# A change to a kernel

A Trainium2 kernel in Tile for eight cores. Each change is traced through the code before it is run; then its result is given, and at the end why.

## The inputs

From the reference program:

~~~python
kernel_name = 'mk_seq_postln_d1_jaxref_r8_65ff3b'
~~~

The reference program's inputs, by name, type and shape, before any split over the cores:

~~~text
L0_attn_hidden_states: bfloat16 [2, 1024, 128]
L0_attn_Wq: bfloat16 [128, 128]
L0_attn_bq: bfloat16 [128]
L0_attn_Wk: bfloat16 [128, 128]
L0_attn_bk: bfloat16 [128]
L0_attn_Wv: bfloat16 [128, 128]
L0_attn_bv: bfloat16 [128]
L0_ffn_ln1_g: bfloat16 [128]
L0_ffn_ln1_b: bfloat16 [128]
L0_ffn_ln2_g: bfloat16 [128]
L0_ffn_ln2_b: bfloat16 [128]
L0_ffn_wq: bfloat16 [128, 128]
L0_ffn_bq: bfloat16 [128]
L0_ffn_wk: bfloat16 [128, 128]
L0_ffn_bk: bfloat16 [128]
L0_ffn_wv: bfloat16 [128, 128]
L0_ffn_bv: bfloat16 [128]
L0_ffn_wo: bfloat16 [128, 128]
L0_ffn_bo: bfloat16 [128]
L0_ffn_gate_w: bfloat16 [128, 8]
L0_ffn_gate_b: bfloat16 [8]
L0_ffn_w1: bfloat16 [8, 128, 512]
L0_ffn_b1: bfloat16 [8, 512]
L0_ffn_w2: bfloat16 [8, 512, 128]
L0_ffn_b2: bfloat16 [8, 128]
~~~

## The kernel

This version passes the check below. Parts that the changes do not touch are left out, as marked.

~~~python
import contextlib
import math
import concourse.bass as bass
from concourse import mybir
BF = mybir.dt.bfloat16
F16 = mybir.dt.float16
F32 = mybir.dt.float32
I32 = mybir.dt.int32
U32 = mybir.dt.uint32
ACT = mybir.ActivationFunctionType
OP = mybir.AluOpType
AX = mybir.AxisListType
ENG = mybir.EngineType
EPS = 1e-5
SCALE = 1.0 / math.sqrt(8.0)
SHIFT2 = 50.0
FW = (130, 128)
ROWS, COVER = 2, 2
ACT_E = ((5, 6, 7), (1, 2, 4, 6, 7))
SUM_LO, SUM_HI = 1e-26, 1e30
GOOD = 8.0 * 128 * 64
def input_shard_spec():
    return {"L0_attn_hidden_states": ("core_a", None, None)}
def redo_with_row_max(tc, ins, out, w, j4, b4):
# ... lines 25 to 32 left out
    ):
        f32 = lambda shape, name: cp.tile(shape, F32, name="r_" + name)
        tmp = lambda shape, name: wp.tile(shape, F32, tag=name, name="r_" + name)
        mm = lambda: psM.tile([128, 512], F32, tag="m", name="r_m")
        every = f32([128, 8, 256], "every")
        mine = f32([128, 256], "mine")
        fin_all = cp.tile([128, 8, 256], BF, name="r_finall")
        fin = cp.tile([128, 256], BF, name="r_fin")
# ... lines 41 to 74 left out
        WT = cp.tile([128, 3, 128], BF, name="r_WT")
        XT = cp.tile([128, 1024], BF, name="r_XT")
        KT, V, Qm = f32([128, 1024], "KT"), f32([128, 8, 128], "V"), f32([128, 2, 16, 128], "Qm")
        pt = psT.tile([128, 2048], BF, tag="t", name="r_t")
# ... lines 79 to 83 left out
        pt = psT.tile([128, 2048], BF, tag="t", name="r_t")
# ... lines 85 to 87 left out
        def queries(t, wq, bias, src):
            p = mm()
            nc.tensor.matmul(p[:, 0:128], wq, src, start=True, stop=True)
            q = tmp([128, 128], "q")
            nc.vector.tensor_scalar(q[:], p[:, 0:128], bias, None, op0=OP.add)
            for h in range(16):
                nc.vector.tensor_scalar(Qm[:, t, h, :], q[:], hm[:, h : h + 1], None, op0=OP.mult)
        def attend(t, mask):
            o = tmp([128, 128], "o")
            for h in range(16):
                s = psS.tile([128, 1024], F32, tag="s", name="r_s")
# ... lines 99 to 117 left out
                ptr = psT.tile([128, 1024], F32, tag="t", name="r_tf")
# ... lines 119 to 132 left out
        def normalise(dst, y):
            st, mv, rs = tmp([128, 6], "st"), tmp([128, 2], "mv"), tmp([128, 1], "rs")
            nc.vector.bn_stats(st[:], y)
            nc.vector.bn_aggr(mv[:], st[:])
            nc.scalar.activation(rs[:], mv[:, 1:2], ACT.Ln, bias=eps[:])
            nc.scalar.activation(rs[:], rs[:], ACT.Exp, scale=-0.5)
            nc.vector.tensor_scalar(dst, y, mv[:, 0:1], rs[:], op0=OP.subtract, op1=OP.mult)
        def transposed(src):
            p = mm()
            nc.tensor.transpose(p[:, 0:128], src, idf[:])
            return p
        res = cp.tile([128, 2, 128], BF, name="r_res")
# ... lines 145 to 177 left out
        ) as cc:
# ... lines 179 to 205 left out
            for t in range(2):
# ... lines 207 to 223 left out
                ix = wp.tile([128, 8], U32, tag="ix", name="r_ix")
# ... lines 225 to 266 left out
def kernel(tc, ins, outs):
    out = outs[0]
    with tc.sbuf_pool(name="const", bufs=1) as cp:
        flag, kept = main_pass(tc, ins, out, cp)
        with tc.If(flag):
            redo_with_row_max(tc, ins, out, kept, kept["j4"], kept["b4"])
def main_pass(tc, ins, out, cp):
    nc = tc.nc
    A = lambda n: ins["L0_attn_" + n]
    Fn = lambda n: ins["L0_ffn_" + n]
    x2 = A("hidden_states")[0, :, :]
    AD = F16
# ... lines 279 to 284 left out
    ):
        spool = contextlib.ExitStack()
        psS = spool.enter_context(tc.psum_pool(name="psS", bufs=2))
        every = [cp.tile([128, 8, 128], AD, name=f"every{t}") for t in range(2)]
        fin_all = [cp.tile([128, 8, FW[t]], BF, name=f"fin{t}") for t in range(2)]
        mine = [cp.tile([128, 128], AD, name=f"mine{t}") for t in range(2)]
        fin = [cp.tile([128, FW[t]], BF, name=f"fmine{t}") for t in range(2)]
        xg = cp.tile([128, 8, 128], BF, name="xg")
        xsrc = x2.rearrange("(p c) f -> p c f", c=8)
        wqkv = cp.tile([128, 3, 128], BF, name="wqkv")
        colb = cp.tile([128, 9], BF, name="colb")
        col = lambda i, ap: nc.sync.dma_start(out=colb[:, i : i + 1], in_=ap[:].unsqueeze(1))
        ident = cp.tile([128, 128], BF, name="ident")
# ... lines 298 to 308 left out
        hm = cp.tile([128, 16], AD, name="hm")
# ... lines 310 to 319 left out
        warm = cp.tile([128, 512], BF, name="warm")
        nc.vector.memset(warm[:], 0.0)
        pid = nc.partition_id()
        pw = psS.tile([128, 1024], F32, tag="S", name="pw")
        def keep_pe(k, tile=pw, n=512):
            for _ in range(k):
                nc.tensor.matmul(tile[:, 0:n], warm[:, 0:128], warm[:, 0:n], start=True, stop=True)
# ... lines 327 to 329 left out
        xb = cp.tile([128, 2, 128], BF, name="xb")
        nc.sync.dma_start(out=xb[:, 0, :], in_=x2[bass.ds(j4 * 192 + 128, 128), :])
        bvb = cp.tile([128, 128], BF, name="bvb")
# ... lines 333 to 342 left out
        w2x = cp.tile([128, 4, 128], BF, name="w2x")
# ... lines 344 to 350 left out
        bob = cp.tile([128, 128], BF, name="bob")
# ... lines 352 to 354 left out
        gw = cp.tile([128, 8], BF, name="gw")
        nc.sync.dma_start(out=gw[:], in_=Fn("gate_w")[:, :])
        gb = cp.tile([128, 8], BF, name="gb")
        nc.sync.dma_start(out=gb[:], in_=Fn("gate_b")[:].unsqueeze(0).broadcast_to([128, 8]))
        b2s = cp.tile([8, 128], BF, name="b2s")
        nc.sync.dma_start(out=b2s[:], in_=Fn("b2")[:, :])
        vt = cp.tile([32, 128], BF, name="vt")
        nc.sync.dma_start(out=vt[:], in_=Fn("b1").rearrange("e (c f) -> (e c) f", f=128))
        w1s = cp.tile([128, 8, 512], BF, name="w1s")
        w2s = cp.tile([128, 32, 128], BF, name="w2s")
        def load_experts():
            nc.vector.tensor_copy(w1s[:, 0, 0:1], mine[1][:, 0:1])
            nc.sync.dma_start(out=w1s[:], in_=Fn("w1").rearrange("e h f -> h e f"))
        def load_experts2():
            nc.vector.tensor_copy(w2s[:, 0, 0:1], every[0][:, 0, 0:1])
            nc.sync.dma_start(out=w2s[:], in_=Fn("w2").rearrange("e (c f) h -> f (e c) h", f=128))
        V1 = cp.tile([128, 12, 16, 9], BF, name="V1")
        V2 = cp.tile([128, 8, 16, 9], BF, name="V2")
# ... lines 373 to 375 left out
        hm4 = cp.tile([128, 4], F32, name="hm4")
        bqm = cp.tile([128, 4], F32, name="bqm")
        HM4 = cp.tile([128, 4, 128], AD, name="HM4")
        nc.vector.tensor_reduce(out=hm4[:], in_=hm[:].rearrange("p (r a) -> p a r", a=4), op=OP.add, axis=AX.X)
        nc.vector.tensor_copy(HM4[:], hm4[:].unsqueeze(2).broadcast_to([128, 4, 128]))
        VEC = cp.tile([128, 9], F32, name="VEC")
        nc.gpsimd.tensor_copy(VEC[:, 0:1], colb[:, 0:1])
        nc.gpsimd.tensor_tensor(out=bqm[:], in0=hm4[:], in1=colb[:, 0:1].broadcast_to([128, 4]), op=OP.mult)
        HM = cp.tile([128, 16, 128], AD, name="HM")
# ... lines 385 to 387 left out
        ones = cp.tile([128, 1], BF, name="ones")
        nc.gpsimd.memset(ones[:], 1.0)
        nc.gpsimd.memset(fin[0][:, 128:130], 0.0)
        iota = cp.tile([128, 8], U32, name="iota")
        nc.gpsimd.iota(iota[:], pattern=[[1, 8]], base=0, channel_multiplier=0)
        ident16 = cp.tile([128, 128], AD, name="ident16")
        nc.gpsimd.tensor_copy(ident16[:], ident[:])
        identf = cp.tile([128, 128], F32, name="identf")
        nc.gpsimd.tensor_copy(identf[:], ident[:])
        mhalf = cp.tile([128, 1], F32, name="mhalf")
        nc.gpsimd.memset(mhalf[:], -0.5)
        epst = cp.tile([128, 1], F32, name="epst")
        nc.gpsimd.memset(epst[:], EPS)
        WT = cp.tile([128, 3, 128], BF, name="WT")
        XT = cp.tile([128, 1088], BF, name="XT")
        KT = cp.tile([128, 1088], AD, name="KT")
        KC = cp.tile([128, 128], AD, name="KC")
        XY = cp.tile([128, 128], BF, name="XY")
        Qs = cp.tile([128, 256], AD, name="Qs")
        KW = cp.tile([128, 320], AD, name="KW")
        Qm4 = cp.tile([128, 4, 128], AD, name="Qm4")
        Qm = cp.tile([128, 2, 16, 128], AD, name="Qm")
        blk = lambda T: T[:, 64:1088].rearrange("p (b k) -> p b k", k=64)
        XTv = XT[:, 64:1088].rearrange("k (p c) -> k c p", c=8)
        pts = [
            psO.tile([128, 1024], BF, tag="O", name="pt0"),
            psO.tile([128, 1024], BF, tag="O", name="pt1"),
            psS.tile([128, 2048], BF, tag="S", name="pt2"),
            psM.tile([128, 1024], BF, tag="m", name="pt3"),
        ]
        ptw = psM.tile([128, 1024], BF, tag="m", name="ptw")
        def xtr(c):
            off = c % 2 * 128
            nc.tensor.transpose(pts[c // 2][:, off : off + 128], xg[:, c, :], ident[:])
        def unpack(g):
            copy = (nc.vector.tensor_copy, nc.scalar.copy)[g % 2]
            copy(XTv[:, 2 * g : 2 * g + 2, :], pts[g][:, 0:256].rearrange("k (c p) -> k c p", p=128))
        def wtr(i, tile, off):
            nc.tensor.transpose(tile[:, off : off + 128], wqkv[:, i, :], ident[:])
# ... lines 427 to 440 left out
        def mask_heads(dst, q, h0, h1):
            nc.vector.tensor_tensor(
                out=dst[:, h0:h1, :], in0=q.unsqueeze(1).broadcast_to([128, h1 - h0, 128]), in1=HM[:, h0:h1, :],
                op=OP.mult,
            )
        pkc = psM.tile([128, 512], F32, tag="m", name="pkc")
# ... lines 447 to 449 left out
        pqa = psO.tile([128, 512], F32, tag="O", name="pqa")
        nc.tensor.matmul(pqa[:, 0:128], WT[:, 0, :], qwin(128), start=True, stop=True)
        pq = psM.tile([128, 512], F32, tag="m", name="pq")
        nc.tensor.matmul(pq[:, 0:192], WT[:, 0, :], qwin(192), start=True, stop=True)
        pkw = psO.tile([128, 512], F32, tag="O", name="pkw")
# ... lines 455 to 471 left out
        ptv = psM.tile([128, 1024], BF, tag="m", name="ptwv")
# ... lines 473 to 476 left out
        def kfull(i):
            pk = psM.tile([128, 512], F32, tag="m", name="pkf")
            parts = (((256, 512),), ((768, 256), (128, 128)))[i]
            off = 0
            evac = []
            for lo, n in parts:
                nc.tensor.matmul(pk[:, off : off + n], WT[:, 1, :], XT[:, lo : lo + n], start=True, stop=True)
                evac.append((KT[:, lo : lo + n], pk[:, off : off + n]))
                off += n
            return lambda: [nc.vector.tensor_copy(*e) for e in evac]
        r4 = lambda ap: ap.rearrange("p (c h d) -> p c h d", h=16, d=8)
        win = lambda T, blk0: T[:, bass.ds(j4 * 192 + 128 + 64 * blk0, 128)]
        def key_cols(T, c):
            if c < 8:
                return T[:, c * 128 : c * 128 + 128]
            if c == 9:
                return XY[:]
            return win(T, {8: 1, 10: 3}[c])
        def vproj(chunks, s0, pool, tag):
            n = len(chunks)
            pv = pool.tile([128, 512], F32, tag=tag, name="pv")
            for i, c in enumerate(chunks):
                nc.tensor.matmul(pv[:, i * 128 : i * 128 + 128], key_cols(XT, c), WT[:, 2, :], start=True, stop=True)
            return pv
        def vA():
            pv = vproj([0, 8, 9], 0, psM, "m")
            nc.vector.tensor_copy(V1[:, 0, :, 0:8], pv[:, 0:128].rearrange("p (h d) -> p h d", d=8))
            nc.vector.tensor_copy(V1[:, 8:10, :, 0:8], r4(pv[:, 128:384]))
        def qB():
            pq = psM.tile([128, 512], F32, tag="m", name="pqg")
            for i, (lo, hi, st) in enumerate(((0, 16, 15), (1, 15, 13))):
                nc.tensor.matmul(
                    pq[:, i * 32 : i * 32 + 32], WT[:, 0, :],
                    blk(XT).rearrange("k b (p c) -> k b p c", c=4)[:, lo:hi:st, :, bass.ds(j4, 1)], start=True, stop=True,
                )
            nc.vector.tensor_scalar(Qs[:, 192:256], pq[:, 0:64], bq1, None, op0=OP.add)
            mask_heads(Qm[:, 1], Qs[:, 128:256], 0, 8)
            mask_heads(Qm[:, 1], Qs[:, 128:256], 8, 16)
        def vB(chunks):
            pv = vproj(chunks, 0, psM, "m")
            if chunks[-1] == 10:
                nc.vector.tensor_copy(V1[:, 10, :, 0:8], pv[:, 384:512].rearrange("p (h d) -> p h d", d=8))
                nc.gpsimd.tensor_copy(V1[64:128, 11, :, 0:8], V1[64:128, 8, :, 0:8])
                chunks = chunks[:-1]
            n = len(chunks)
            nc.vector.tensor_copy(V1[:, chunks[0] : chunks[0] + n, :, 0:8], r4(pv[:, 0 : n * 128]))
        xbv = cp.tile([128, 2, 128], F32, name="xbv")
        def resid():
            nc.gpsimd.tensor_tensor(
                out=xbv[:], in0=xb[:], in1=bvb[:].unsqueeze(1).broadcast_to([128, 2, 128]), op=OP.add
            )
        bvc = cp.tile([128, 128], BF, name="bvc")
        def vecs():
            nc.gpsimd.tensor_copy(VEC[:, 1:9], colb[:, 1:9])
            nc.gpsimd.tensor_copy(bvc[:], VEC[:, 8:9].broadcast_to([128, 128]))
        chk = cp.tile([128, 4, 16], F32, name="chk")
        def safe_count():
            cl = wp.tile([128, 4, 16], F32, tag="cl", name="cl")
            nc.gpsimd.tensor_scalar(cl[:], chk[:], SUM_LO, SUM_HI, op0=OP.max, op1=OP.min)
            nc.vector.tensor_tensor(out=cl[:], in0=cl[:], in1=chk[:], op=OP.is_equal)
            with nc.allow_low_precision("a count up to 64"):
                nc.vector.tensor_reduce(out=fin[0][:, 128:129], in_=cl[:], op=OP.add, axis=AX.XY)
        def all_safe():
            pc = psM.tile([128, 512], F32, tag="m", name="pc")
            nc.tensor.matmul(pc[0:1, 0:8], ones[:], fin_all[0][:, :, 128], start=True, stop=True)
            tot = cp.tile([1, 1], F32, name="tot")
            nc.vector.tensor_reduce(out=tot[:], in_=pc[0:1, 0:8], op=OP.add, axis=AX.X)
            bad = cp.tile([1, 1], I32, name="bad")
            nc.vector.tensor_scalar(bad[:], tot[:], GOOD, None, op0=OP.not_equal)
            return nc.values_load(bad[:], min_val=0, max_val=1, skip_runtime_bounds_check_because="a comparison result")
# ... lines 547 to 550 left out
        ) as cc:
            class Job:
                def __init__(self, pair, KQ, O, V, shift, fix, tot, sset):
                    self.pair, self.KQ, self.O, self.V = pair, KQ, O, V
                    self.shift, self.fix, self.tot, self.sset = shift, fix, tot, sset
                def S(self):
                    self.s = psS.tile([128, 1024], F32, tag="S", name="S")
# ... lines 558 to 578 left out
                def E(self):
                    self.p = pp.tile([128, 1024], BF, tag="P", name="P")
                    w = self.width
                    nc.scalar.activation(self.p[:, 0:w], self.s[:, 0:w], ACT.Exp, bias=self.shift, scale=SCALE)
                def F(self):
                    return any([self.fix(self.p, off, nq, vc, hs) for (off, nq, vc, q0, hs) in self.pieces])
# ... lines 585 to 628 left out
            def fixB(P, off, nq, vc, hs):
                if vc == 7:
                    v = P[:, off : off + 256].rearrange("p (h q) -> p h q", h=4)
                    nc.gpsimd.memset(v[:, :, 32:48], 0.0)
                return vc == 7
            def rstd(var, name, scale=None, act=False):
                rs = wp.tile([128, 1], F32, tag="rs" + name, name="rs")
# ... lines 636 to 639 left out
                ve = wp.tile([128, 1], F32, tag="ve" + name, name="ve")
# ... lines 641 to 646 left out
            def stats(y):
                st = wp.tile([128, 6], F32, tag="st", name="st")
                nc.vector.bn_stats(st[:], y)
                mv = wp.tile([128, 2], F32, tag="mv", name="mv")
                nc.vector.bn_aggr(mv[:], st[:])
                return mv[:, 0:1], mv[:, 1:2]
            def normed(O, k, dst):
                rec = wp.tile([128, 16], F32, tag="rec", name="rec")
                nc.vector.reciprocal(rec[:], O[:, 0:16, 8])
                nc.vector.tensor_tensor(
                    out=dst.rearrange("p (h d) -> p h d", d=8), in0=O[:, 0:16, 0:8],
                    in1=rec[:].unsqueeze(2).broadcast_to([128, 16, 8]), op=OP.mult,
                )
                nc.vector.tensor_copy(chk[:, k, :], O[:, 0:16, 8])
            og = cp.tile([128, 16, 9], F32, name="og")
            nc.gpsimd.memset(og[:], 0.0)
            def take_diag():
                for a in range(4):
                    nc.vector.tensor_copy(
                        og[64:96, a:16:4, :], OT["1", 1][32 * a : 32 * a + 32, 16 + a : 32 : 4, :]
                    )
            x1 = cp.tile([128, 2, 128], F32, name="x1")
            Q2m = cp.tile([128, 2, 16, 128], AD, name="Q2m")
            K2T = cp.tile([128, 2, 512], AD, name="K2T")
            class Fin1:
                def __init__(self, t):
                    self.t = t
                def a(self, O, spare=None):
                    t = self.t
                    self.y = y = wp.tile([128, 128], F32, tag="y", name="y")
                    if t == 1:
                        osum = wp.tile([128, 16, 9], F32, tag="osum", name="osum")
                        nc.vector.tensor_tensor(out=osum[:], in0=O[:, 0:16, :], in1=og[:], op=OP.add)
                        O = osum
                    normed(O, t, y[:])
                    nc.vector.tensor_tensor(out=y[:], in0=y[:], in1=xbv[:, t, :], op=OP.add)
                    self.m, self.v = stats(y[:])
                    rs = rstd(self.v, "a", 1.0 + EPS)
                    if spare:
                        spare()
                    self.z = wp.tile([128, 128], AD, tag="z", name="z")
                    nc.vector.tensor_scalar(self.z[:], y[:], self.m, rs[:], op0=OP.subtract, op1=OP.mult)
                def b(self):
                    t = self.t
                    pz = psM.tile([128, 1024], AD, tag="m", name="pz")
                    nc.tensor.transpose(pz[:, 0:128], self.z[:], ident16[:])
                    nc.vector.tensor_scalar(mine[t][:], pz[:, 0:128], g1, b1l, op0=OP.mult, op1=OP.add)
                    inc = cc.remote_dma_broadcast_einops(
                        every[t][:], mine[t][:], remote_sem=cc.sems[t], repeat="R p f -> S p R f"
                    )
                    cc.wait_inc(cc.sems[t], inc, acquire=[every[t][:]])
                def c(self):
                    t = self.t
                    pq = psM.tile([128, 512], F32, tag="m", name="pq2")
                    nc.tensor.matmul(pq[:, 0:128], w2x[:, 0, :], mine[t][:], start=True, stop=True)
                    q2 = wp.tile([128, 128], AD, tag="q2", name="q2")
                    nc.vector.tensor_scalar(q2[:], pq[:, 0:128], bq2, None, op0=OP.add)
                    mask_heads(Q2m[:, t], q2[:], 0, 8)
                    mask_heads(Q2m[:, t], q2[:], 8, 16)
                def x1a(self):
                    self.rs1 = rstd(self.v, "b")
                def x1b(self):
                    nc.vector.tensor_scalar(
                        x1[:, self.t, :], self.y[:], self.m, self.rs1[:], op0=OP.subtract, op1=OP.mult
                    )
                def d(self):
                    t = self.t
                    pk = psM.tile([128, 512], F32, tag="m", name="pk3")
                    nc.tensor.matmul(pk[:], w2x[:, 1, :], every[t][:, bass.ds(b4, 4), :], start=True, stop=True)
                    nc.vector.tensor_copy(K2T[:, t, 0:128], pk[:, 0:128])
                    nc.vector.tensor_copy(K2T[:, t, 128:512], pk[:, 128:512])
                def e(self):
                    self.e1()
                    self.e2()
                def e1(self):
                    t = self.t
                    self.pv = pv = psM.tile([128, 512], F32, tag="m", name="pv3")
                    for s in range(4):
                        nc.tensor.matmul(
                            pv[:, s * 128 : s * 128 + 128], every[t][:, bass.ds(b4 + s, 1), :], w2x[:, 2, :],
                            start=True, stop=True,
                        )
                def e2(self):
                    t = self.t
                    nc.vector.tensor_copy(V2[:, 4 * t : 4 * t + 4, :, 0:8], r4(self.pv[:]))
            bo2 = cp.tile([128, 128], F32, name="bo2")
            B1C = cp.tile([128, 32], F32, name="B1C")
            NB1 = cp.tile([128, 32], F32, name="NB1")
            B1b = cp.tile([128, 32], BF, name="B1b")
            bw = cp.tile([128, 8], AD, name="bw")
            b2f = [cp.tile([128, 128], AD, name=f"b2f{t}") for t in range(2)]
            esel = cp.tile([128, 8, 128], AD, name="esel")
            ohT = cp.tile([128, 128], AD, name="ohT")
            dvsel = [cp.tile([8, 1], F32, name=f"dvsel{t}") for t in range(2)]
            def expert_consts():
                for t in range(2):
                    nc.gpsimd.memset(b2f[t][:], 0.0)
                nc.gpsimd.memset(ohT[:], 0.0)
                nc.gpsimd.tensor_copy(esel[:], ident16[:, 0:8].unsqueeze(2).broadcast_to([128, 8, 128]))
                for t in range(2):
                    nc.gpsimd.memset(dvsel[t][:], 1.0)
                    for e in ACT_E[t]:
                        nc.gpsimd.affine_select(
                            out=dvsel[t][:], in_=dvsel[t][:], compare_op=OP.not_equal, fill=0.0, base=-e,
                            pattern=[[0, 1]], channel_multiplier=1,
                        )
            def biases():
                pb = psM.tile([128, 512], F32, tag="m", name="pb")
                nc.tensor.matmul(pb[:, 0:128], bvc[:], w2x[:, 3, :], start=True, stop=True)
                nc.vector.tensor_tensor(out=bo2[:], in0=pb[:, 0:128], in1=bob[:], op=OP.add)
                pt = psM.tile([128, 1024], BF, tag="m", name="ptv")
                nc.tensor.transpose(pt[:, 0:32], vt[:], ident[0:32, 0:32])
                nc.vector.tensor_copy(B1C[:], pt[:, 0:32])
                nc.vector.tensor_scalar(NB1[:], B1C[:], -1.0, None, op0=OP.mult)
                nc.vector.tensor_copy(B1b[:], pt[:, 0:32])
            fold = {}
            def fold1(e):
                if e == 0:
                    fold["p"] = psM.tile([128, 512], F32, tag="m", name="pf")
                pf = fold["p"]
                for c in range(4):
                    i = e * 4 + c
                    nc.tensor.matmul(
                        pf[:, e : e + 1], w2s[:, i, :], B1b[:, i : i + 1], start=(c == 0), stop=(c == 3),
                    )
                if e == 7:
                    nc.vector.tensor_copy(bw[:], pf[:, 0:8])
            def fold2():
                pt = psM.tile([128, 1024], AD, tag="m", name="ptf")
                nc.tensor.transpose(pt[0:8, 0:128], bw[:], ident16[:])
                for t in range(2):
                    nc.vector.scalar_tensor_tensor(
                        out=b2f[t][0:8, :], in0=pt[0:8, 0:128], scalar=dvsel[t][:], in1=b2s[:], op0=OP.mult, op1=OP.add
                    )
            late = [None]
            class Tail:
                def __init__(self, t, exposed):
                    self.t, self.exposed = t, exposed
                    self.mids, self.pms, self.pys = {}, {}, {}
                def a(self, O):
                    t = self.t
                    self.on = wp.tile([128, 128], AD, tag="on", name="on")
                    normed(O, 2 + t, self.on[:])
                def pre(self):
                    self.x1b = wp.tile([128, 128], F32, tag="x1b", name="x1b")
                    nc.gpsimd.tensor_tensor(out=self.x1b[:], in0=x1[:, self.t, :], in1=bo2[:], op=OP.add)
                def b(self):
                    pz = psM.tile([128, 1024], AD, tag="m", name="pzo")
                    nc.tensor.transpose(pz[:, 0:128], self.on[:], ident16[:])
                    self.onT = wp.tile([128, 128], AD, tag="onT", name="onT")
                    nc.vector.tensor_copy(self.onT[:], pz[:, 0:128])
                def c(self):
                    po = psM.tile([128, 512], F32, tag="m", name="po")
                    nc.tensor.matmul(po[:, 0:128], self.onT[:], w2x[:, 3, :], start=True, stop=True)
                    self.x2t = wp.tile([128, 128], F32, tag="x2t", name="x2t")
                    nc.vector.tensor_tensor(out=self.x2t[:], in0=po[:, 0:128], in1=self.x1b[:], op=OP.add)
                    self.m, v = stats(self.x2t[:])
                    self.rs = rstd(v, "c", act=self.exposed)
                def c2(self):
                    m, rs = self.m, self.rs
                    self.z = wp.tile([128, 128], AD, tag="z2", name="z2")
                    nc.vector.tensor_scalar(self.z[:], self.x2t[:], m, rs[:], op0=OP.subtract, op1=OP.mult)
                    self.acc0 = wp.tile([128, 128], F32, tag="acc0", name="acc0")
                    if self.exposed:
                        self.acc1 = wp.tile([128, 128], F32, tag="acc1", name="acc1")
                        self.accs = [(self.x2t[:], self.acc0[:]), (x1[:, self.t, :], self.acc1[:])]
                        return
                    self.accs = [(self.acc0[:], self.acc0[:])]
                    nc.gpsimd.tensor_tensor(out=self.acc0[:], in0=self.x2t[:], in1=x1[:, self.t, :], op=OP.add)
                def merge(self):
                    nc.vector.tensor_tensor(out=self.acc0[:], in0=self.acc0[:], in1=self.acc1[:], op=OP.add)
                def d(self):
                    pz = psM.tile([128, 1024], AD, tag="m", name="pz2")
                    nc.tensor.transpose(pz[:, 0:128], self.z[:], ident16[:])
                    self.pz = pz
                    if not self.exposed:
                        self.d2()
                def d2(self):
                    self.h2 = wp.tile([128, 128], AD, tag="h2", name="h2")
                    nc.vector.tensor_scalar(self.h2[:], self.pz[:, 0:128], g2, b2l, op0=OP.mult, op1=OP.add)
                def gate(self):
                    pg = psM.tile([128, 512], F32, tag="m", name="pg")
                    nc.tensor.matmul(pg[:, 0:8], self.h2[:], gw[:], start=True, stop=True)
                    self.lgt = wp.tile([128, 8], F32, tag="lgt", name="lgt")
                    nc.vector.tensor_tensor(out=self.lgt[:], in0=pg[:, 0:8], in1=gb[:], op=OP.add)
                def ga(self):
                    self.mx = wp.tile([128, 8], F32, tag="mx", name="mx")
                    nc.vector.max(self.mx[:], self.lgt[:])
                def gb(self):
                    self.ix = wp.tile([128, 8], U32, tag="ix", name="ix")
                    nc.vector.max_index(self.ix[:], self.mx[:], self.lgt[:])
                def gc(self):
                    self.oh = wp.tile([128, 8], F32, tag="oh", name="oh")
                    nc.vector.tensor_tensor(
                        out=self.oh[:], in0=iota[:], in1=self.ix[:, 0:1].broadcast_to([128, 8]), op=OP.is_equal
                    )
                def ohb_(self):
                    self.ohb = wp.tile([128, 8], AD, tag="ohb", name="ohb")
                    nc.vector.tensor_copy(self.ohb[:], self.oh[:])
                def w1(self, e):
                    if late[0]:
                        pm = late[0].tile([128, 512], F32, tag="t", name="pmt")
                    else:
                        pm = psM.tile([128, 512], F32, tag="m", name="pm")
                    for f in range(4):
                        nc.tensor.matmul(
                            pm[:, f * 128 : f * 128 + 128], w1s[:, e, f * 128 : f * 128 + 128], self.h2[:],
                            start=True, stop=True,
                        )
                    self.pms[e] = pm
                def relu(self, e):
                    pm = self.pms[e]
                    mid = wp.tile([128, 512], AD, tag="mid", name="mid", bufs=4)
                    if e in ACT_E[self.t]:
                        for f in range(4):
                            sl = slice(f * 128, f * 128 + 128)
                            nc.scalar.activation(mid[:, sl], pm[:, sl], ACT.Relu, bias=B1C[:, e * 4 + f : e * 4 + f + 1])
                    else:
                        nc.vector.tensor_tensor(
                            out=mid[:].rearrange("p (c q) -> p c q", c=4),
                            in0=pm[:].rearrange("p (c q) -> p c q", c=4),
                            in1=NB1[:, e * 4 : e * 4 + 4].unsqueeze(2).broadcast_to([128, 4, 128]), op=OP.max,
                        )
                    self.mids[e] = mid
                def wr(self, e):
                    self.w1(e)
                    self.relu(e)
                def gate2(self):
                    pz = psM.tile([128, 1024], AD, tag="m", name="pz3")
                    nc.tensor.transpose(pz[0:8, 0:128], self.ohb[:], ident16[:])
                    nc.vector.tensor_copy(ohT[0:8, :], pz[0:8, 0:128])
                def gate3(self):
                    pbb = psM.tile([128, 512], F32, tag="m", name="pbb")
                    nc.tensor.matmul(pbb[:, 0:128], ohT[:], b2f[self.t][:], start=True, stop=True)
                    nc.vector.tensor_tensor(out=self.acc0[:], in0=pbb[:, 0:128], in1=self.acc0[:], op=OP.add)
                def w2(self, e):
                    mid = self.mids[e]
                    if late[0] and e % 2:
                        py = psM.tile([128, 512], F32, tag="m", name="py")
                    else:
                        py = psO.tile([128, 512], F32, tag="O", name="py")
                    if self.exposed:
                        nc.tensor.matmul(py[:, 0:128], esel[:, e, :], b2f[self.t][:], start=True, stop=False)
                    for f in range(4):
                        nc.tensor.matmul(
                            py[:, 0:128], mid[:, f * 128 : f * 128 + 128], w2s[:, e * 4 + f, :],
                            start=(not self.exposed and f == 0), stop=(f == 3),
                        )
                    self.pys[e] = py
                def acc(self, e, k=0):
                    src, dst = self.accs[k]
                    nc.vector.scalar_tensor_tensor(
                        out=dst, in0=self.pys[e][:, 0:128], scalar=self.oh[:, e : e + 1], in1=src,
                        op0=OP.mult, op1=OP.add,
                    )
                    self.accs[k] = dst, dst
                def wa(self, e):
                    self.w2(e)
                    self.acc(e)
                def fin1(self):
                    self.fin1a()
                    self.fin1b()
                def fin1a(self):
                    self.st = wp.tile([128, 6], F32, tag="st", name="st")
                    nc.vector.bn_stats(self.st[:], self.acc0[:])
                def fin1b(self):
                    mv = wp.tile([128, 2], F32, tag="mv", name="mv")
                    nc.vector.bn_aggr(mv[:], self.st[:])
                    self.m = mv[:, 0:1]
                    self.rs = rstd(mv[:, 1:2], "f", act=self.exposed)
                def fin2(self):
                    t = self.t
                    eng = nc.vector if self.exposed else nc.gpsimd
                    eng.tensor_scalar(
                        fin[t][:, 0:128], self.acc0[:], self.m, self.rs[:], op0=OP.subtract, op1=OP.mult
                    )
                    inc = cc.remote_dma_broadcast_einops(
                        fin_all[t][:], fin[t][:], remote_sem=cc.sems[2 + t], repeat="R p f -> S p R f"
                    )
                    cc.wait_inc(cc.sems[2 + t], inc, acquire=[fin_all[t][:]])
            OT = {}
            def O1(t):
                def get():
                    if ("1", t) not in OT:
                        OT["1", t] = psO.tile([128, 16 + 16 * t, 9], F32, tag="O", name=f"O1{t}")
                    return OT["1", t]
                return get
            def O2(t):
                def get():
                    if ("2", t) not in OT:
                        OT["2", t] = psO.tile([128, 16, 9], F32, tag="O", name=f"O2{t}")
                    return OT["2", t]
                return get
            def kq(K, Q):
                return lambda vc, hs, q0, nq: (K(vc, slice(0, 128)), Q[:, hs[0] : hs[0] + len(hs), q0 : q0 + nq])
            def kq_rows(K, Q):
                def get(vc, hs, q0, nq):
                    rows = slice(hs[0] * 8, hs[0] * 8 + 32)
                    return K(vc, rows), Q[rows, :, q0 : q0 + nq]
                return get
            def K1f(vc, rows):
                if vc == 0:
                    return KC[rows, :]
                if vc >= 8:
                    lo = {8: 64, 10: 192, 11: 64}[vc]
                    return KW[rows, lo : lo + 128]
                return KT[rows, vc * 128 : vc * 128 + 128]
            V1f = lambda vc, h: V1[:, vc, h, :]
            K2f = lambda vc, rows: K2T[rows, vc // 4, (vc % 4) * 128 : (vc % 4) * 128 + 128]
            V2f = lambda vc, h: V2[:, vc, h, :]
            jobs = []
            for t in range(2):
                ss = {}
                tot = 384 if t == 0 else 128 + 128 + 112
                jobs += [
                    Job(p, kq(K1f, Qm[:, t]), O1(t), V1f, 0.0, nofix if t == 0 else fixB, tot, ss) for p in s1_jobs(t)
                ]
            for j in jobs[0:ROWS]:
                j.KQ = kq_rows(K1f, Qm4)
            nA1 = 5
            n1 = len(jobs)
            s2 = []
            for t in range(2):
                ss = {}
                us = [[(vc, 0, 128, list(range(4 * r, 4 * r + 4)))] for vc in range(8) for r in range(4)]
                s2 += [
                    Job(us[i : i + 2], kq(K2f, Q2m[:, t]), O2(t), V2f, -SHIFT2, nofix, 1024, ss)
                    for i in range(0, 32, 2)
                ]
            jobs += s2[0:8] + s2[16 : 16 + COVER] + s2[8:16] + s2[16 + COVER :]
            n = len(jobs)
            nA2 = n1 + 16 + COVER
            f1 = [Fin1(t) for t in range(2)]
            tl = [Tail(0, False), Tail(1, True)]
            fill, pre = {}, {}
            before = lambda i, f: pre.setdefault(i, []).append(f)
            at = lambda i, f: fill.setdefault(i, []).append(f)
            at(0, qB)
            at(2, lambda: vB([1, 2, 3, 4]))
            at(3, lambda: vB([5, 6, 7, 10]))
            at(4, resid)
            at(n1 + 9, expert_consts)
            at(1, lambda: kfull(0)())
            at(nA1, vecs)
            at(nA1 + 5, take_diag)
            s = nA1 - 1
            at(s, lambda: f1[0].a(OT["1", 0], kfull(1)))
            at(s + 3, f1[0].b)
            at(s + 4, f1[0].c)
            at(s + 5, f1[0].x1a)
            at(s + 7, f1[0].x1b)
            before(s + 7, f1[0].d)
            at(s + 8, f1[0].e)
            at(s + 7, load_experts2)
            s = n1 - 1
            at(s, lambda: f1[1].a(OT["1", 1]))
            at(s + 3, f1[1].b)
            at(s + 4, f1[1].c)
            at(s + 6, biases)
            before(s + 7, f1[1].d)
            at(s + 9, f1[1].e)
            at(s + 3, load_experts)
            at(s + 5, f1[1].x1a)
            at(s + 8, f1[1].x1b)
            at(s + 10, tl[0].pre)
            at(s + 10, tl[1].pre)
            for e in range(8):
                at(s + 10 + e // 2, lambda e=e: fold1(e))
            at(s + 15, fold2)
            s = nA2 - 1
            t0 = tl[0]
            at(s, lambda: t0.a(OT["2", 0]))
            at(s + 1, t0.b)
            at(s + 2, t0.c)
            at(s + 2, t0.c2)
            before(s + 5, t0.d)
            for f in (t0.gate, t0.ga, t0.gb, t0.gc, t0.ohb_, lambda: t0.wr(0)):
                before(s + 6, f)
            at(s + 7, lambda: t0.wr(1))
            at(s + 8, t0.gate2)
            at(s + 8, lambda: t0.wa(0))
            at(s + 9, lambda: t0.wr(2))
            at(s + 10, lambda: t0.wa(1))
            at(s + 10, t0.gate3)
            at(s + 11, lambda: t0.wr(3))
            at(s + 12, lambda: t0.wa(2))
            at(s + 13, lambda: t0.wr(4))
            at(s + 13, lambda: t0.wa(3))
            jobs[0].S()
            jobs[0].E()
            jobs[1].S()
            jobs[1].E()
            pwo = psO.tile([128, 512], F32, tag="O", name="pwo")
            keep_pe(2, pwo)
            vA()
            keep_pe(1, pwo)
            pend = []
            for i in range(n):
                if i + 2 < n:
                    jobs[i + 2].S()
                    jobs[i + 2].E()
                for f in pre.get(i, []):
                    f()
                for j in pend:
                    j.PV()
                pend = []
                if jobs[i].F():
                    pend.append(jobs[i])
                else:
                    jobs[i].PV()
                for f in fill.get(i, []):
                    f()
            spool.close()
            mids = lambda b: out[b, 128:896, :].rearrange("(j p) f -> p j f", p=192)
            with tc.psum_pool(name="psT", bufs=4) as psT:
                t1 = tl[1]
                def keep_warm(k):
                    for _ in range(k):
                        pw = psT.tile([128, 512], F32, tag="t", name="pw")
                        nc.tensor.matmul(pw[:], warm[:, 0:128], warm[:], start=True, stop=True)
                late[0] = psT
                t1.a(OT["2", 1])
                t0.wr(5)
                t0.wr(6)
                t1.b()
                t0.w2(4)
                t1.c()
                t0.w1(7)
                t0.w2(5)
                t0.acc(4)
                t0.acc(5)
                t0.w2(6)
                keep_warm(3)
                t1.c2()
                t0.relu(7)
                t1.d()
                t0.acc(6)
                t1.d2()
                safe_count()
                t1.w1(0)
                t1.w1(1)
                t1.relu(0)
                t1.relu(1)
                t1.gate()
                t0.w2(7)
                t1.w1(2)
                t1.relu(2)
                t1.w1(3)
                t0.acc(7)
                t1.ga()
                t0.fin1a()
                t1.gb()
                t1.relu(3)
                t1.gc()
                t0.fin1b()
                t1.w2(0)
                t1.acc(0, 0)
                t1.wr(4)
                t1.w1(5)
                t1.w2(1)
                t1.acc(1, 1)
                t1.relu(5)
                t1.w2(3)
                t1.acc(3, 0)
                t1.wr(6)
                t0.fin2()
                t1.w2(2)
                t1.acc(2, 1)
                t1.wr(7)
                t1.w2(5)
                t1.acc(5, 0)
                t1.w2(4)
                t1.acc(4, 1)
                t1.merge()
                t1.w2(6)
                t1.acc(6)
                t1.w2(7)
                t1.acc(7)
                for b in range(2):
                    nc.sync.dma_start(out=mids(b)[0:128], in_=fin_all[0][:, 4 * b : 4 * b + 4, 0:128])
                t1.fin1()
                t1.fin2()
                flag = all_safe()
            for b in range(2):
                eng = (nc.sync, nc.gpsimd)[b]
                eng.dma_start(out=mids(b)[128:192], in_=fin_all[1][0:64, 4 * b : 4 * b + 4, :])
            for g, base in enumerate((0, 960, 64, 896)):
                eng = (nc.scalar, nc.gpsimd, nc.sync, nc.gpsimd)[g]
                eng.dma_start(
                    out=out[:, base : base + 64, :].rearrange("b (p j) f -> p b (j f)", j=4),
                    in_=fin_all[1][64 + 16 * g : 80 + 16 * g, :, :].rearrange("p (b j) f -> p b (j f)", b=2),
                )
        kept = dict(
            ident=ident, hm=hm, colb=colb, xg=xg, w2x=w2x, gw=gw, w1s=w1s, w2s=w2s, wqkv=wqkv, bvb=bvb, bob=bob,
            vt=vt, b2s=b2s, gb=gb, iota=iota, j4=j4, b4=b4,
        )
    return flag, kept
~~~

## The check

Each version is built for the chip and then run in the instruction-level simulator with its race detector on. The run must end, and the outputs must be finite and agree with the reference within bounds. A version can fail by a data race, a semaphore race, a deadlock, NaN or inf, wrong values, a read of memory that it has not written, or a refusal by the build. The simulator fills memory that was never written with NaN and refuses most reads of bytes that still belong to an earlier tile. Tile gives a tile its slot at its first write; tiles of one tag take their slots in the order in which the code first writes them, while other ready work may be reordered; a deadlock over slots is found when the kernel is built.

## Change 1, to the kernel above

~~~diff
--- before.py
+++ after.py
@@ -1000,12 +1000,12 @@
             at(s + 7, load_experts2)
             s = n1 - 1
             at(s, lambda: f1[1].a(OT["1", 1]))
-            at(s + 3, f1[1].b)
+            before(s + 4, f1[1].b)
             at(s + 4, f1[1].c)
             at(s + 6, biases)
             before(s + 7, f1[1].d)
             at(s + 9, f1[1].e)
-            at(s + 3, load_experts)
+            at(s + 4, load_experts)
             at(s + 5, f1[1].x1a)
             at(s + 8, f1[1].x1b)
             at(s + 10, tl[0].pre)
~~~

### Trace

1. The diff, hunk by hunk.
 - `f1[1].b` leaves `fill[s + 3]` for `pre[s + 4]`, with `s = n1 - 1`. It touches one psM slot (tag "m", tile `pz`, [128,1024] F16 = 2048 bytes, one bank), `self.z`, `mine[1]`, `every[1]` and `cc.sems[1]`.
 - `load_experts` leaves `fill[s + 3]` for `fill[s + 4]`. It touches `mine[1]` column 0, `w1s` and one DMA on the sync queue.

2. Emission order around the move. A trip runs `jobs[i + 2].S()`, `.E()`, then `pre[i]`, the pending PVs, F or PV, then `fill[i]`.
 - Before: S/E of job s+5, F/PV of s+3, `b`, `load_experts`; then S/E of s+6, F/PV of s+4, `c`.
 - After: S/E of s+5, F/PV of s+3; then S/E of s+6, `b`, F/PV of s+4, `c`, `load_experts`.
 So `b` slips behind a single S/E pair, and the load slips behind one whole attention step plus `c`.

3. Does `c` still follow its producer? `c` multiplies by `mine[t][:]`, and `b` writes it with `nc.vector.tensor_scalar(mine[t][:], pz[:, 0:128], g1, b1l, ...)`. Within trip s+4, `for f in pre.get(i, [])` runs ahead of `for f in fill.get(i, [])`, so the write is traced first and Tile records the dependency. `at(s + 4, f1[1].c)` is closed.

4. Does `load_experts` read `mine[1]` unwritten? Its first line is `nc.vector.tensor_copy(w1s[:, 0, 0:1], mine[1][:, 0:1])`. Left in `fill[s + 3]` it would now precede `b` and read unwritten bytes. The second hunk moves it to `fill[s + 4]`, after `pre[s + 4]`, so the bytes are written under that name. The DMA into `w1s` then overwrites the copied column, a tracked write after write. This suspicion is closed by `at(s + 4, load_experts)`.

5. Is `w1s` still loaded before use? Its first printed use is `t0.wr(0)` in `pre[nA2 - 1 + 6]`. With `nA2 = n1 + 16 + COVER` = n1+18, that is trip n1+23; the load is traced at trip n1+3. Twenty trips remain, and the read depends on the DMA in any case.

6. Does any consumer of `every[1]` or `Q2m[:, 1]` come too early?
 - `before(s + 7, f1[1].d)` reads `every[1]` three trips after `b` and its `cc.wait_inc(..., acquire=[every[t][:]])`.
 - Jobs `s2[16:18]` use `Q2m[:, 1]`. They sit at n1+8 and n1+9, so S is traced at trips n1+6 and n1+7, that is s+7 and s+8. `c` is at s+4.
 - `s2[8:16]` starts at n1+10, S at trip s+9; its `K2T[:, 1]` comes from `d` at s+7. PV of that job is at s+11, after `V2` from `e` at s+9.
 None moves ahead of its producer.

7. Does holding `self.z` longer tie up a slot? Tag "z" is used only by the two Fin1 objects; Tail uses "z2". `f1[0].b` read its z at trip 7 at the latest by `at(s + 3, f1[0].b)` with s = 4. No third tile waits on it. `self.y` is held until `x1b` at s+8, as already required.

8. Can the slot order in psM form a cycle? Between the old and new places of `b` only S and E stand; S writes psS tag "S" and E writes `pp` tag "P". Hence the sequence of first writes under tag "m" keeps `pz` at the same rank. `pz` is freed by the Vector write of `mine[1]`, which needs only `z` and earlier work. S of job s+6 ahead of it needs the slot of job s+4, freed by E(s+4), traced two trips before. PE's in-order matmuls therefore meet no wait pointing forward.

9. Semaphores and peers. `cc.sems[t]` gives stage t its own semaphore, and the send is traced before its wait, in the same relative order on each core. Could a fix on GpSimd now be stuck behind it? `pend` at trip s+4 could hold only job s+3 = n1+2, a second-stage job built with `nofix`; its own F was traced before `b` anyway. `every[1]` has its own const tile with no earlier reader, so an arriving write meets nobody. The body of `s1_jobs`, and hence n1, is left out; no step above needs its number.

10. Weighing. No operand, shape or engine changes. The riskiest access is the copy from `mine[1]` in `load_experts`, and `at(s + 4, load_experts)` together with pre running before fill closes it. The forecast is that the version runs to its end with the same values.

Verdict before the run: it passes the check (chance of passing: 96 in 100).

### Result

The version passed the check.

## Why change 1 passed

A near version read memory that it had not written, or went out of bounds:

~~~text
concourse.bass_interp.WorkerFailure: Worker process crashed during simulation: 1 (exit code 1), 2 (exit code 1), 3 (exit code 1), 4 (exit code 1), 5 (exit code 1), 6 (exit code 1), 7 (exit code 1), 8 (exit code 1)
Worker 1 raised RuntimeError: Attempt to read data for sbuf tensor mine1_119 (id: 11) accessed memory that's uninitialized
(The other workers' errors are in this exception's `raised`, and on stderr.)
~~~

From that version to this one:

~~~diff
--- before.py
+++ after.py
@@ -1006,5 +1006,5 @@
             before(s + 7, f1[1].d)
             at(s + 9, f1[1].e)
-            at(s + 3, load_experts)
+            at(s + 4, load_experts)
             at(s + 5, f1[1].x1a)
             at(s + 8, f1[1].x1b)
~~~

The place most likely to break was the first line of `load_experts`, `nc.vector.tensor_copy(w1s[:, 0, 0:1], mine[1][:, 0:1])`, which reads `mine[1]`. The only printed writer on this path is `nc.vector.tensor_scalar(mine[t][:], ...)` in `f1[1].b`. Tile builds its dependencies from the accesses in traced order, so a read traced before any write has no producer to wait for. That rule comes from the Tile model and the message agrees with it.

Each trip runs `pre.get(i, [])` before `fill.get(i, [])`. With `before(s + 4, f1[1].b)` and `at(s + 4, load_experts)` the write is traced first, and the copy waits for it.

The near version differs in one line, `at(s + 3, load_experts)`. There the copy is traced in trip s+3 and `b` only in trip s+4. Its run stopped on `mine1_119`, "accessed memory that's uninitialized", which names the tensor of that copy. In the kernel before the change both calls stood in `fill[s + 3]`, and `f1[1].b` was appended earlier, which protected the same read.

`c` is safe by the same order: it stays in `fill[s + 4]`, after `pre[s + 4]`.

On a chip. No chip run of this version is shown, and a pass in the simulator leaves that open.

The trace in hindsight. The forecast was right. Step 4 decided it, and named the exact failure of the near version: "it would now precede `b` and read unwritten bytes". Step 7 holds: the trip is 4 + 3 = 7, and "No third tile waits on it" stands, because the printed main pass gives tag "z" to the two `Fin1` tiles alone. Step 6 recounts correctly: `s2[16:18]` at n1+8 and n1+9, S traced at s+7 and s+8. Step 9 names n1 as resting on left-out lines, without using it. The result settles the slot-cycle doubt of step 8 for this build.

To carry over. When a step that writes a tile moves between the `before` and `at` lists, find every reader of that tile, including a one-column copy that seems only to time a DMA, and check that it is still traced after the write.
